# A change to a kernel

A Trainium2 kernel in raw Bass. Each change is traced through the code before it is run; then its result is given, and at the end why.

## The inputs

The reference program's inputs, by name, type and shape:

~~~text
x: float32 [6250, 256]
src: int32 [206250]
dst: int32 [206250]
L0_gnn_W: float32 [256, 256]
L0_gnn_attn_l: float32 [4, 64]
L0_gnn_attn_r: float32 [4, 64]
L0_gnn_bias: float32 [256]
L0_mix_Wq: float32 [256, 256]
L0_mix_bq: float32 [256]
L0_mix_Wk: float32 [256, 256]
L0_mix_bk: float32 [256]
L0_mix_Wv: float32 [256, 256]
L0_mix_bv: float32 [256]
L0_mix_Wo: float32 [256, 256]
L0_mix_bo: float32 [256]
L0_mix_W1: float32 [256, 1024]
L0_mix_b1: float32 [1024]
L0_mix_W2: float32 [1024, 256]
L0_mix_b2: float32 [256]
L0_mix_ln1_g: float32 [256]
L0_mix_ln1_b: float32 [256]
L0_mix_ln2_g: float32 [256]
L0_mix_ln2_b: float32 [256]
L0_ffn_router_w1: float32 [256, 128]
L0_ffn_router_b1: float32 [128]
L0_ffn_router_w2: float32 [128, 6]
L0_ffn_router_b2: float32 [6]
L0_ffn_expert_w1: float32 [6, 256, 256]
L0_ffn_expert_b1: float32 [6, 256]
L0_ffn_expert_w2: float32 [6, 256, 256]
L0_ffn_expert_b2: float32 [6, 256]
L0_ffn_expert_w3: float32 [6, 256, 256]
L0_ffn_expert_b3: float32 [6, 256]
~~~

## The kernel

This version passes the check below. Parts that the changes do not touch are left out, as marked.

~~~python
from contextlib import ExitStack
import concourse.bass as bass
from concourse import mybir
N, D, E, H, HD = 6250, 256, 206250, 4, 64
P = 125
NT = N // P
TE = 128
PAIR = 2
NP = -(-E // (TE * PAIR))
EPAD = NP * PAIR * TE
BATCH = 4
BODY = 4
SLOTS = BATCH * BODY
SB = BATCH // PAIR
ROUNDS = -(-(NP + NT) * PAIR // SLOTS)
CH = -(-(ROUNDS * SLOTS // PAIR + 4) // 128)
ROW = D + H
NCB = NT + 1
MH, MD = 8, 32
FF = 1024
RH = 128
NE = 6
MT = 2
NJ = NT // MT
EPS = 1e-5
AU = 5
HALF = NP // 2
KV_ROUNDS = NT // 2
KLOADS = 4
WLOADS = 23
WEXT_LINKS = 8
PACK = 64
NPACK = (CH * 128 - 2) // 4
BATCHES = ROUNDS * BODY
DEPTH = 4
assert N == NT * P and NP == 2 * HALF and NT % AU == 0 and KV_ROUNDS + NT + DEPTH - 1 < ROUNDS and BODY == 4
class Chain:
    def __init__(self, engine, semaphore):
        self.engine, self.semaphore, self.base, self.n = engine, semaphore, 0, 0
    def start(self, base):
        self.base, self.n = base, 0
    def __call__(self, instruction):
        self.n += 1
        instruction.then_inc(self.semaphore, 1)
        self.engine.wait_ge(self.semaphore, self.base + self.n)
def unpack(packed, digit):
    value = packed // PACK ** digit if digit else packed
    return (value % PACK if digit < 3 else value).with_bounds(min_val=0, max_val=NT)
def past(engine, semaphore, value):
    if not isinstance(value, int) or value > 0:
        engine.wait_ge(semaphore, value)
def gps_layer(nc, x, src, dst, gW, attn_l, attn_r, gbias, Wq, bq, Wk, bk, Wv, bv, Wo, bo, W1, b1, W2, b2,
# ... lines 53 to 55 left out
    ALU = mybir.AluOpType
    ACT = mybir.ActivationFunctionType
    AX = mybir.AxisListType.X
    ds = bass.ds
    feat_d = nc.dram_tensor("feat_d", (N, ROW), fp32, kind="Internal").ap()
    xn_d = nc.dram_tensor("xn_d", (N, D), fp32, kind="Internal").ap()
    xT_d = nc.dram_tensor("xT_d", (NT * 128, 2 * P), fp32, kind="Internal").ap()
    xx_d = nc.dram_tensor("xx_d", (N, D), fp32, kind="Internal").ap()
    base_d = nc.dram_tensor("base_d", (N, D), fp32, kind="Internal").ap()
    blk_d = nc.dram_tensor("blk_d", (1, CH * 128), i32, kind="Internal").ap()
# ... lines 66 to 68 left out
    with ctx:
        def sb(name, shape, dt=fp32, where=ctx):
            return where.enter_context(nc.sbuf_tensor(name, shape, dt))
        def sem(name):
            return ctx.enter_context(nc.semaphore(name))
# ... lines 74 to 92 left out
        hid = sb("hid", [128, 2, 2, MT * P])
        hs = sb("hs", [128, 2, 2, 2, 2, MT * P], half)
        sb("unused", [128, 3 * NE * 2 * D - (4 + 16) * MT * P])
        wext = sb("wext", [128, 2, D + 2 * H], fp32, edge)
# ... lines 97 to 109 left out
        kvbd = sb("kvbd", [128, 2, 128 + H], fp32, edge)
        first = sb("first", [1, NP], i32, tables)
        pos = sb("pos", [1, 2, NP], fp32, tables)
        step = sb("step", [128, CH], fp32, tables)
# ... lines 114 to 122 left out
        G = sb("G", [128, SLOTS, ROW], fp32, edge)
        idx = sb("idx", [128, SLOTS], i32, edge)
        S = sb("S", [128, BODY, BATCH, P], fp32, edge)
        ST = sb("ST", [128, 2, BATCH * TE], bf16, edge)
# ... lines 127 to 161 left out
        mb = sb("mb", [P, MT, D], fp32, experts)
        mx = sb("mx", [P, 2, MT, D], fp32, experts)
        mf = sb("mf", [P, MT, D], fp32, experts)
        me = sb("me", [P, MT, D], fp32, experts)
# ... lines 166 to 173 left out
        bank = [ctx.enter_context(nc.psum_tensor(f"bank{i}", [128, 512], fp32)) for i in range(8)]
# ... lines 175 to 296 left out
        m_h2l = sem("m_h2l")
        m_o = sem("m_o")
        m_oa = sem("m_oa")
        m_st = sem("m_st")
        m_ch = sem("m_ch")
        block = ctx.enter_context(nc.Block())
        def settle(engine):
            engine.sem_inc(s_turn, 1)
        @block.sync
        def _(sp):
            with nc.allow_non_contiguous_dma("first destination of each pair, biases by partition"):
                sp.dma_start(first[:, :], dst2[:, 0:1].rearrange("t e -> e t")).then_inc(s_first, 16)
            gl = [(wext[:, :, 0:D], gW.rearrange("(c p) n -> p c n", p=128)),
                  (lr[:, 0, :], attn_l.rearrange("h d -> (h d)").partition_broadcast(128)),
# ... lines 311 to 313 left out
            def load_x(t, u):
                sp.dma_start(xin[:, u, :], x[ds(t * P, P), :]).then_inc(s_xin[u], 16)
# ... lines 316 to 322 left out
            def store_xn(i, u):
                t = i * AU + u
                sp.wait_ge(s_xn, t + 1)
                sp.dma_start(xn_d[ds(t * P, P), :], xn[:, u, :]).then_inc(s_xns[u], 16)
                sp.wait_ge(s_xs, t + 1)
                sp.dma_start(xx_d[ds(t * P, P), :], xs[:, u, :]).then_inc(s_xss[u], 16)
# ... lines 329 to 349 left out
            nl = [(bqc[:, :], bq.rearrange("(c p) -> p c", p=128)),
# ... lines 351 to 353 left out
                  (eb2c[:, :, :], eb2.rearrange("e (c p) -> p e c", p=128))]
            assert len(wl) + len(nl) == WLOADS and len(kl) == KLOADS
            for to, of in kl:
                sp.dma_start(to, of).then_inc(s_kload, 16)
# ... lines 358 to 372 left out
            def load_xm(m):
                past(sp, s_pq, m)
                sp.dma_start(xm[:, 0, :], xT_d[ds(m * 128, 128), :]).then_inc(s_xm, 16)
            def load_xr(m):
                past(sp, s_res, m)
                sp.dma_start(xr[:, :], xn_d[ds(m * P, P), :]).then_inc(s_xr, 16)
            def load_xo(m):
                past(sp, s_o, m)
                sp.dma_start(xo[:, :], xx_d[ds(m * P, P), :]).then_inc(s_xo, 16)
            def store_base(m):
                sp.wait_ge(s_o, m + 1)
                sp.dma_start(base_d[ds(m * P, P), :], ob[:, :]).then_inc(s_os, 16)
# ... lines 385 to 403 left out
            def load_base(j):
                sp.wait_ge(m_x, j)
                sp.dma_start(mb[:, :, :], base_d[ds(j * MT * P, MT * P), :].rearrange("(s p) n -> p s n", p=P)
                             ).then_inc(m_b, 16)
            def store_out(j):
                sp.wait_ge(m_oa, MT * NE * (j + 1))
                sp.dma_start(out[ds(j * MT * P, MT * P), :].rearrange("(s p) n -> p s n", p=P), mx[:, 1, :, :]
                             ).then_inc(m_st, 16)
            sp.wait_ge(s_acc, SB * (BATCHES + 1))
# ... lines 413 to 421 left out
        def _(pool):
# ... lines 423 to 434 left out
            def edge_rows(c):
                if c >= 2:
                    pool.wait_ge(s_tf, c - 1)
                at_pair = bass.IndirectOffsetOnAxis(ap=tpi[:, 0, c:c + 1], axis=0)
                pool.indirect_dma_start(sg[:, c % 2, :], None, src2, at_pair).then_inc(s_tg[c % 2], 16)
                pool.indirect_dma_start(dg[:, c % 2, :], None, dst2, at_pair).then_inc(s_tg[c % 2], 16)
# ... lines 441 to 451 left out
            def gather(bt, k):
                pool.wait_ge(s_idx[bt], k + 1)
                settle(pool)
                for j in range(bt * BATCH, (bt + 1) * BATCH):
                    pool.indirect_dma_start(G[:, j, :], None, feat_d,
                                            bass.IndirectOffsetOnAxis(ap=idx[:, j:j + 1], axis=0)
                                            ).then_inc(s_g[bt], 16)
# ... lines 459 to 478 left out
            def rows_before_experts(j):
# ... lines 480 to 485 left out
                pool.wait_ge(m_b, (j + 1) * 16)
                past(pool, m_oa, (j - 1) * (NE * MT) + MT)
                for s in range(MT):
                    last = pool.tensor_tensor(mx[:, 0, s, :], mf[:, s, :], mb[:, s, :], ALU.add)
                last.then_inc(m_x, 1)
            pool.wait_ge(m_rc, 1)
# ... lines 492 to 498 left out
        def _(act):
            def deviations(i):
                act.wait_ge(s_mv, i + 1)
                act.activation(rstd[:, 0, :], mv[:, :, 1], ACT.Sqrt, bias=eps[0:P, :]).then_inc(s_sd, 1)
            def block_T(i, u):
                t = i * AU + u
                act.wait_ge(s_xt, t + 1)
                past(act, s_xts[u], i * 32)
                act.activation(xT[:, u, :], bank[4 + u % 2][:, 0:2 * P], ACT.Copy).then_inc(s_xte, 1)
                act.wait_ge(s_xte, t + 1)
                act.dma_start(xT_d[ds(t * 128, 128), :], xT[:, u, :]).then_inc(s_xts[u], 16)
            def features(i, u):
                t = i * AU + u
                act.wait_ge(s_f, t + 1)
                act.activation(nodes[:, ds(t, 1), :].rearrange("p t h -> p (t h)"),
                               bank[6 + u % 2][0:P, D:ROW + H], ACT.Copy)
                act.activation(fe[:, u, :], bank[6 + u % 2][0:P, 0:ROW], ACT.Copy).then_inc(s_fe, 1)
                act.wait_ge(s_fe, t + 1)
                act.dma_start(feat_d[ds(t * P, P), :], fe[:, u, :]).then_inc(s_xts[u], 16)
            def first_round(i, last):
                block_T(i, 0)
                for u in range(AU):
                    if u + 1 < AU:
                        block_T(i, u + 1)
                    elif not last:
                        deviations(i + 1)
                    features(i, u)
# ... lines 526 to 530 left out
            def indices(bt, k):
                act.activation(idx[:, bt * BATCH:(bt + 1) * BATCH],
                               srct[:, ds(k * (SLOTS // PAIR) + bt * SB, SB), :].rearrange("p s u -> p (s u)"),
                               ACT.Copy).then_inc(s_idx[bt], 1)
            def transposes_out(n, par):
                act.wait_ge(s_st, n + 1)
                act.activation(ST[0:P, par, :], bank[0][0:P, :], ACT.Copy).then_inc(s_ste, 1)
            def edge_weights(n, bt):
                act.wait_ge(s_arg, n + 1)
                act.activation(G[:, bt * BATCH:(bt + 1) * BATCH, D:ROW], arg[:, 2, :, :], ACT.Exp
                               ).then_inc(s_w, 1)
# ... lines 542 to 548 left out
            def edges(k, bt, last=False):
                n = k * BODY + bt
                if not last or bt + 2 < BODY:
                    act.wait_ge(s_er, n + 1)
                    transposes_out(n + 2, bt % 2)
                if not last or bt + 1 < BODY:
                    edge_weights(n + 1, (bt + 1) % BODY)
                if not last:
                    indices((bt + 1) % BODY, k + 1 + (bt + 1) // BODY)
            def keys(i, u):
                act.wait_ge(s_km, i * 2 + u + 1)
                act.activation(ke[:, u, :], ke[:, u, :], ACT.Exp).then_inc(s_ke, 1)
# ... lines 561 to 569 left out
            def queries_in(m):
                act.wait_ge(s_pq, m + 1)
                past(act, s_pa, m)
                for c in range(2):
                    last = act.activation(qb[:, c, :], bank[7][:, c * P:(c + 1) * P], ACT.Identity,
                                          bias=bqc[:, c:c + 1])
                last.then_inc(s_qb, 1)
            def queries_exp(m):
                act.wait_ge(s_qm, m + 1)
                act.activation(qe[:, :, :], qe[:, :, :], ACT.Exp).then_inc(s_qe, 1)
            def attention_T(m):
                act.wait_ge(s_pT, m + 1)
                past(act, s_po, m)
                act.activation(aT[:, :, :].rearrange("p c n -> p (c n)"), bank[4][:, 0:2 * P], ACT.Copy
                               ).then_inc(s_aT, 1)
            def deviation(i, blocks):
                if 1 in blocks:
                    act.wait_ge(s_mv1, i)
                if 3 in blocks:
                    act.wait_ge(s_mv2, i - 2)
                act.activation(zs[:, 20:22], zs[:, 17:20:2], ACT.Sqrt, bias=eps[0:P, :]).then_inc(s_sdm, 1)
            def norm_T(m):
                act.wait_ge(s_fy, m + 1)
                past(act, s_fh, m * 2)
                act.activation(yT[:, :, :].rearrange("p c n -> p (c n)"), bank[4][:, 0:2 * P], ACT.Copy
                               ).then_inc(s_yT, 1)
            def keep_norm(m):
                act.wait_ge(s_y, m + 1)
                past(act, s_r2, m)
                act.activation(y[:, 1, :], y[:, 0, :], ACT.Copy).then_inc(s_yc, 1)
            def hidden(m, half):
                act.wait_ge(s_fh, m * 2 + half + 1)
                past(act, s_fw if half else s_fa, m)
                for c in range(4):
                    ch = half * 4 + c
                    last = act.activation(hT[:, ch, :], bank[6 + half][:, c * P:(c + 1) * P], ACT.Relu,
                                          bias=b1c[:, ch:ch + 1])
                last.then_inc(s_h, 1)
# ... lines 608 to 639 left out
            def elu_exp(j, s):
                act.wait_ge(m_em, j * MT + s + 1)
                act.activation(me[:, s, :], me[:, s, :], ACT.Exp).then_inc(m_ee, 1)
            def row_deviations(j):
                act.wait_ge(m_mv, j + 1)
                act.activation(mw[:, :, 1, 0:1], mw[:, :, 0, 1:2], ACT.Sqrt, bias=eps[0:P, :]).then_inc(m_sd, 1)
            def rows_T(j):
                act.wait_ge(m_fT, j + 1)
                past(act, m_cl, j)
                act.activation(mfT[:, :, :].rearrange("p c n -> p (c n)"), bank[0][:, 0:2 * MT * P],
                               ACT.Copy).then_inc(m_fe, 1)
            def router_hidden(j):
                act.wait_ge(m_r, j + 1)
                act.activation(mrh[:, :], bank[1][:, 0:MT * P], ACT.Relu, bias=rb1c[:, :]).then_inc(m_rr, 1)
            def router_exps(j):
                act.wait_ge(m_lm, j + 1)
                act.activation(mw[:, :, 3, 0:NE], mw[:, :, 2, 0:NE], ACT.Exp).then_inc(m_le, 1)
            def top_exps(j):
                act.wait_ge(m_d, j + 1)
                act.activation(mw[:, :, 8, 0:1], mw[:, :, 7, 0:1], ACT.Exp).then_inc(m_de, 1)
            def weights_T(j):
                act.wait_ge(m_wT, j + 1)
                past(act, m_bb, j)
                act.activation(wtT[:, :, :], bank[2][0:NE, 128:128 + MT * P].rearrange("p (s n) -> p s n", s=MT),
                               ACT.Copy).then_inc(m_we, 1)
            def place(j):
                act.wait_ge(m_fe, j + 1)
                past(act, m_h1, j * NE)
                act.activation(ms[:, 0, :, :], mfT[:, :, :], ACT.Copy).then_inc(m_c, 1)
            def relus(j, e, layer):
                done, at_bank, bias, done_r, done_l = (
                    (m_h1, 3, eb1c, m_h1r, m_h1l), (m_h2, 4, eb2c, m_h2r, m_h2l))[layer]
                act.wait_ge(done, j * NE + e + 1)
                past(act, done_l, j * NE + e)
                for to in (hid[:, layer, :, :], hs[:, layer, e % 2, 0, :, :]):
                    for c in range(2):
                        last = act.activation(to[:, c, :], bank[at_bank][:, c * MT * P:(c + 1) * MT * P],
                                              ACT.Relu, bias=bias[:, e, c:c + 1])
                last.then_inc(done_r, 1)
            def tile_of_experts(j, ahead):
                for e in range(NE):
                    if e + 1 < NE:
                        relus(j, e + 1, 0)
                    elif ahead:
                        relus(j + 1, 0, 0)
                    if ahead:
                        if e == 3:
                            rows_T(j + 1)
                        if e == 4:
                            place(j + 1)
                    relus(j, e, 1)
                    if e == 0:
                        top_exps(j)
                        if ahead:
                            for s in range(MT):
                                elu_exp(j + 1, s)
                    if e == 2:
                        weights_T(j)
                        if ahead:
                            row_deviations(j + 1)
                    if ahead:
                        if e == 3:
                            router_hidden(j + 1)
                        if e == 5:
                            router_exps(j + 1)
            def weights_high(e):
                for layer, w in enumerate((x1, x2, x3)):
                    act.activation(xh[layer][:, e, :, :], w[:, e, :, :], ACT.Copy).then_inc(m_xh, 1)
# ... lines 708 to 725 left out
        def _(dve):
# ... lines 727 to 740 left out
            dve.wait_ge(s_first, 16)
            tab(dve.tensor_copy(pos[:, 0, :], first[:, :]))
            tab(dve.tensor_scalar(pos[:, 0, :], pos[:, 0, :], 0.5, 1.0 / P, ALU.add, ALU.mult))
            tab(dve.tensor_scalar(first[:, :], pos[:, 0, :], -0.5, None, ALU.add))
            dve.wait_ge(s_const, 5)
            dve.tensor_tensor(pos[:, 0, :], first[:, :], pos[:, 1, :], ALU.add).then_inc(s_pos, 1)
            dve.wait_ge(s_tpe, 1)
            for c in range(CH):
# ... lines 749 to 818 left out
            def one_hots(n, ring):
                columns = dstt[:, ds(n * SB, SB), :].rearrange("p s u -> p (s u)")
                dve.tensor_tensor(S[:, ring, :, :], iota[:, :].unsqueeze(1).to_broadcast([128, BATCH, P]),
                                  columns.unsqueeze(2).to_broadcast([128, BATCH, P]), ALU.is_equal
                                  ).then_inc(s_S, 1)
            def packed(pair):
                return dve.value_load(pack[0:1, 0, ds(pair, 1)], min_val=0, max_val=PACK ** 4 - 1)
            def add_sums(n, blocks):
                for q, b in enumerate(blocks):
                    dve.wait_ge(s_sum, n * SB + q + 1)
                    if not isinstance(n, int) or n * SB + q > 0:
                        dve.wait_ge(s_acc, n * SB + q)
                    dve.tensor_tensor(acc[:, ds(b * ROW, ROW)], bank[2 + q][0:P, 0:ROW],
                                      acc[:, ds(b * ROW, ROW)], ALU.add).then_inc(s_acc, 1)
# ... lines 833 to 844 left out
            def messages(n, bt):
                slots = G[:, bt * BATCH:(bt + 1) * BATCH, :]
                dve.wait_ge(s_w, n + 1)
                features = slots[:, :, 0:D].rearrange("p j (h d) -> p j h d", h=H)
                dve.tensor_tensor(features, features,
                                  slots[:, :, D:ROW].unsqueeze(3).to_broadcast([128, BATCH, H, HD]), ALU.mult
                                  ).then_inc(s_msg, 1)
            ahead = {}
            def edges(k, bt, last=False):
# ... lines 854 to 856 left out
                add_sums(n, [unpack(ahead[0], bt % 2 * SB + q) for q in range(SB)])
                more = not last or bt + 1 < BODY
                if more:
                    exponents(n + 1, (bt + 1) % BODY, k + 1 + (bt + 1) // BODY)
                if not last or bt + 3 < BODY:
                    dve.wait_ge(s_sum, n * SB + SB)
                    one_hots(n + 3, (bt + 3) % BODY)
# ... lines 864 to 869 left out
            for digit in (2, 1, 0):
                for which in range(2):
                    more = digits[which][:, :, 3] if digit == 2 else packf[:, which, :]
                    pch(dve.scalar_tensor_tensor(out=packf[:, which, :], in0=more, scalar=float(PACK),
                                                 in1=digits[which][:, :, digit], op0=ALU.mult, op1=ALU.add))
# ... lines 875 to 884 left out
            def keys_in(i, u):
                m = i * 2 + u
                dve.wait_ge(s_kmm[u], i + 1)
                dve.wait_ge(s_ka[u], i)
                kch.start(m)
                dve.tensor_tensor(vb[:, u, :, 0:128], bank[4][0:P, D:2 * D].rearrange("p (c n) -> p c n", c=2),
                                  rows[0:P, BV, :].rearrange("p (c n) -> p c n", c=2), ALU.add)
                kch(dve.tensor_tensor(kb[:, u, :], bank[4][0:P, 0:D], rows[0:P, BK, :], ALU.add))
                dve.tensor_scalar(ke[:, u, :], kb[:, u, :], 0.0, None, ALU.min).then_inc(s_km, 1)
            def keys_phi(i, u):
                dve.wait_ge(s_ke, i * 2 + u + 1)
                dve.scalar_tensor_tensor(out=kb[:, u, :], in0=kb[:, u, :], scalar=0.0, in1=ke[:, u, :],
                                         op0=ALU.max, op1=ALU.add).then_inc(s_kp, 1)
# ... lines 898 to 916 left out
            def queries_low(m):
                dve.wait_ge(s_qb, m + 1)
                dve.tensor_scalar(qe[:, :, :], qb[:, :, :], 0.0, None, ALU.min).then_inc(s_qm, 1)
            def queries_phi(m):
                dve.wait_ge(s_qe, m + 1)
                dve.scalar_tensor_tensor(out=qb[:, :, :], in0=qb[:, :, :], scalar=0.0, in1=qe[:, :, :],
                                         op0=ALU.max, op1=ALU.add).then_inc(s_qp, 1)
# ... lines 924 to 926 left out
                both = bank[5][0:P, 0:2 * (128 + H)].rearrange("p (c n) -> p c n", c=2)
                z = zs[:, 0:2 * H]
                mch.start(m * 2)
                mch(dve.tensor_scalar(z.rearrange("p (c h) -> p c h", c=2), both[:, :, 128:128 + H], 1e-6, None,
                                      ALU.add))
                mch(dve.reciprocal(z, z))
                dve.tensor_tensor(at[:, :].rearrange("p (c h d) -> p c h d", c=2, h=H),
                                  both[:, :, 0:128].rearrange("p c (h d) -> p c h d", h=H),
                                  z.rearrange("p (c h) -> p c h", c=2).unsqueeze(3).to_broadcast([P, 2, H, MD]),
                                  ALU.mult).then_inc(s_at, 1)
            rch = [Chain(dve, s_rch), Chain(dve, s_r2ch)]
            def moments(k, m, bias, column, mean_var):
                if k == 1:
                    dve.wait_ge(s_r2, m + 1)
                rch[k].start(m * 2)
                rch[k](dve.tensor_tensor(res[:, k, :], res[:, k, :], rows[0:P, bias, :], ALU.add))
                rch[k](dve.bn_stats(zs[:, 32 + 8 * k:38 + 8 * k], res[:, k, :]))
                settle(dve)
                dve.bn_aggr(zs[:, column:column + 2], zs[:, 32 + 8 * k:38 + 8 * k]).then_inc(mean_var, 1)
            nln = [Chain(dve, s_lch), Chain(dve, s_l2ch)]
            def reciprocals(i):
                dve.wait_ge(s_sdm, i)
                dve.reciprocal(zs[:, 22:24], zs[:, 20:22]).then_inc(s_rs, 1)
                dve.wait_ge(s_rs, i + 1)
            def norm(k, m, gain, shift, to):
                mean = 16 + 2 * k
                nln[k].start(m)
                nln[k](dve.scalar_tensor_tensor(out=res[:, k, :], in0=res[:, k, :], scalar=zs[:, mean:mean + 1],
                                                in1=rows[0:P, gain, :], op0=ALU.subtract, op1=ALU.mult))
                return dve.scalar_tensor_tensor(out=to, in0=res[:, k, :], scalar=zs[:, 22 + k:23 + k],
                                                in1=rows[0:P, shift, :], op0=ALU.mult, op1=ALU.add)
            def first_residual(m):
                dve.wait_ge(s_po, m + 1)
                dve.wait_ge(s_xr, (m + 1) * 16)
                dve.tensor_tensor(res[:, 0, :], bank[5][0:P, 0:D], xr[:, :], ALU.add).then_inc(s_res, 1)
                dve.wait_ge(s_res, m + 1)
                moments(0, m, BO, 16, s_mv1)
            def first_norm(m):
                past(dve, s_fy, m)
                past(dve, s_yc, m)
                norm(0, m, G1, E1, y[:, 0, :]).then_inc(s_y, 1)
            def second_residual(m):
                dve.wait_ge(s_fw, m + 1)
                dve.wait_ge(s_yc, m + 1)
                past(dve, s_o, m)
                dve.tensor_tensor(res[:, 1, :], bank[6][0:P, 0:D], y[:, 1, :], ALU.add).then_inc(s_r2, 1)
            och = Chain(dve, s_och)
            def result(m):
                past(dve, s_os, m * 16)
                och.start(m)
                och(norm(1, m, G2, E2, ob[:, :]))
                dve.wait_ge(s_xo, (m + 1) * 16)
                dve.tensor_tensor(ob[:, :], ob[:, :], xo[:, :], ALU.add).then_inc(s_o, 1)
            def mixer_round(i, blocks=range(DEPTH)):
                k = i + KV_ROUNDS
                edges(k, 0)
                if 3 in blocks:
                    moments(1, i - 3, B2, 18, s_mv2)
                edges(k, 1)
                if 0 in blocks:
                    queries_low(i)
                if 1 in blocks:
                    first_residual(i - 1)
                edges(k, 2)
                if 0 in blocks:
                    queries_phi(i)
                if 1 in blocks or 3 in blocks:
                    reciprocals(i)
                if 1 in blocks:
                    first_norm(i - 1)
                edges(k, 3)
                if 0 in blocks:
                    attention(i)
                if 3 in blocks:
                    result(i - 3)
                if 2 in blocks:
                    second_residual(i - 2)
            for i in range(DEPTH - 1):
                mixer_round(i, range(i + 1))
            with dve.Fori(DEPTH - 1, NT) as i:
                mixer_round(i)
            for i in range(NT, NT + DEPTH - 1):
                mixer_round(i, range(i - NT + 1, DEPTH))
            with dve.Fori(KV_ROUNDS + NT + DEPTH - 1, ROUNDS - 1) as k:
                for bt in range(BODY):
                    edges(k, bt)
            for bt in range(BODY):
                edges(ROUNDS - 1, bt, last=True)
            rest = packed(BATCHES // 2)
            add_sums(BATCHES, [unpack(rest, q) for q in range(SB)])
            mc = Chain(dve, m_ch)
            def row_moments(j):
                dve.wait_ge(m_x, j + 1)
                for s in range(MT):
                    mc(dve.bn_stats(mw[:, s, 10, 0:6], mx[:, 0, s, :]))
                settle(dve)
                for s in range(MT):
                    last = dve.bn_aggr(mw[:, s, 0, 0:2], mw[:, s, 10, 0:6])
                last.then_inc(m_mv, 1)
            def norm_rows(j):
                dve.wait_ge(m_sd, j + 1)
                mc(dve.reciprocal(mw[:, :, 1, 1:2], mw[:, :, 1, 0:1]))
                for s in range(MT):
                    last = dve.tensor_scalar(mf[:, s, :], mx[:, 0, s, :], mw[:, s, 0, 0:1], mw[:, s, 1, 1:2],
                                             ALU.subtract, ALU.mult)
                last.then_inc(m_f, 1)
            def logits_low(j):
                dve.wait_ge(m_l, j + 1)
                logits = bank[2][0:P, 0:MT * 8].rearrange("p (s n) -> p s n", s=MT)[:, :, 0:NE]
                mc(dve.tensor_tensor(mw[:, :, 2, 0:NE], logits,
                                     rb2r[0:P, :].unsqueeze(1).to_broadcast([P, MT, NE]), ALU.add))
                mc(dve.tensor_reduce(mw[:, :, 1, 2:3].rearrange("p s n -> p (s n)"), mw[:, :, 2, 0:NE], AX, ALU.max))
                dve.tensor_tensor(mw[:, :, 2, 0:NE], mw[:, :, 2, 0:NE],
                                  mw[:, :, 1, 2:3].to_broadcast([P, MT, NE]), ALU.subtract).then_inc(m_lm, 1)
            def top_two(j):
                dve.wait_ge(m_le, j + 1)
                mc(dve.tensor_reduce(mw[:, :, 1, 3:4].rearrange("p s n -> p (s n)"), mw[:, :, 3, 0:NE], AX, ALU.add))
                mc(dve.reciprocal(mw[:, :, 1, 4:5], mw[:, :, 1, 3:4]))
                mc(dve.tensor_tensor(mw[:, :, 3, 0:NE], mw[:, :, 3, 0:NE],
                                     mw[:, :, 1, 4:5].to_broadcast([P, MT, NE]), ALU.mult))
                for s in range(MT):
                    settle(dve)
                    mc(dve.max(mw[:, s, 4, :], mw[:, s, 3, :]))
                    settle(dve)
                    mc(dve.max_index(mi[:, s, :], mw[:, s, 4, :], mw[:, s, 3, :]))
                dve.tensor_tensor(mw[:, :, 7, 0:1], mw[:, :, 4, 1:2], mw[:, :, 4, 0:1], ALU.subtract
                                  ).then_inc(m_d, 1)
            def routing_weights(j):
                dve.wait_ge(m_de, j + 1)
                mc(dve.tensor_copy(mw[:, :, 5, :], mi[:, :, :]))
                mc(dve.tensor_scalar(mw[:, :, 8, 1:2], mw[:, :, 8, 0:1], 1.0, None, ALU.add))
                mc(dve.reciprocal(mw[:, :, 8, 2:3], mw[:, :, 8, 1:2]))
                mc(dve.tensor_tensor(mw[:, :, 8, 3:4], mw[:, :, 8, 0:1], mw[:, :, 8, 2:3], ALU.mult))
                for s in range(MT):
                    for r in range(2):
                        mc(dve.tensor_scalar(mw[:, s, 11 + r, 0:NE], iota[0:P, 0:NE], mw[:, s, 5, r:r + 1],
                                             mw[:, s, 8, 2 + r:3 + r], ALU.is_equal, ALU.mult))
                past(dve, m_wT, j)
                dve.tensor_tensor(wt[:, :, :], mw[:, :, 11, 0:NE], mw[:, :, 12, 0:NE], ALU.add).then_inc(m_wt, 1)
                dve.wait_ge(m_wt, j + 1)
            def add_biases(j):
                dve.wait_ge(m_bb, j + 1)
                dve.wait_ge(m_oa, (j * NE + 3) * MT)
                dve.tensor_tensor(mx[:, 1, :, :].rearrange("p s n -> p (s n)"),
                                  mx[:, 1, :, :].rearrange("p s n -> p (s n)"), bank[7][0:P, 0:MT * D], ALU.add
                                  ).then_inc(m_s, 1)
                dve.wait_ge(m_s, j + 1)
            def add_expert(j, e):
                if e == 0:
                    past(dve, m_st, j * 16)
                for s in range(MT):
                    dve.wait_ge(m_o, (j * NE + e) * MT + s + 1)
                    if e >= 1:
                        dve.wait_ge(m_oa, (j * NE + e - 1) * MT + s + 1)
                    dve.scalar_tensor_tensor(out=mx[:, 1, s, :], in0=bank[5 + s][0:P, 0:D],
                                             scalar=wt[:, s, e:e + 1], in1=mx[:, 1 if e else 0, s, :],
                                             op0=ALU.mult, op1=ALU.add).then_inc(m_oa, 1)
            def rows_low(j):
                dve.wait_ge(m_c, j + 1)
                dve.tensor_tensor(ms[:, 1, :, :], mfT[:, :, :], ms[:, 0, :, :], ALU.subtract).then_inc(m_cl, 1)
            def hidden_low(j, e, layer):
                dve.wait_ge((m_h1r, m_h2r)[layer], j * NE + e + 1)
                dve.tensor_tensor(hs[:, layer, e % 2, 1, :, :], hid[:, layer, :, :], hs[:, layer, e % 2, 0, :, :],
                                  ALU.subtract).then_inc((m_h1l, m_h2l)[layer], 1)
            def weights_low(e):
                for layer, w in enumerate((x1, x2, x3)):
                    dve.wait_ge(m_xh, e * 3 + layer + 1)
                    dve.tensor_tensor(xl[layer][:, e, :, :], w[:, e, :, :], xh[layer][:, e, :, :], ALU.subtract
                                      ).then_inc(m_xl, 1)
            def tile_of_experts(j, ahead, first=False):
                for e in range(NE):
                    if e + 1 < NE:
                        hidden_low(j, e + 1, 0)
                    elif ahead:
                        hidden_low(j + 1, 0, 0)
                    if ahead and e == 4:
                        rows_low(j + 1)
                    hidden_low(j, e, 1)
                    if e == 0:
                        top_two(j)
                        if not first:
                            add_expert(j - 1, NE - 1)
                    if e == 1:
                        routing_weights(j)
                    if e == 4:
                        add_biases(j)
                    if ahead:
                        if e == 2:
                            row_moments(j + 1)
                        if e == 5:
                            logits_low(j + 1)
                    if e >= 1:
                        add_expert(j, e - 1)
                    if ahead and e == 2:
                        norm_rows(j + 1)
            dve.wait_ge(s_acc, SB * (BATCHES + 1))
            sums_of_weights = acc[:, :].rearrange("p (t n) -> p t n", n=ROW)[:, 0:NT, D:ROW]
            mc(dve.tensor_scalar(sums_of_weights, sums_of_weights, 1e-37, None, ALU.max))
            dve.reciprocal(sums_of_weights, sums_of_weights).then_inc(m_rc, 1)
            mc(dve.memset(mw[:, :, 3, :], -1.0))
            for e in range(2):
                weights_low(e)
            row_moments(0)
            norm_rows(0)
            for e in range(2, NE):
                weights_low(e)
            rows_low(0)
            logits_low(0)
            hidden_low(0, 0, 0)
            before = mc.n
            tile_of_experts(0, True, first=True)
            links = mc.n - before
            with dve.Fori(1, NJ - 1) as j:
                mc.start(before + j * links)
                tile_of_experts(j, True)
            mc.start(before + (NJ - 1) * links)
            tile_of_experts(NJ - 1, False)
            add_expert(NJ - 1, NE - 1)
        @block.tensor
        def _(pe):
            pe.wait_ge(s_vconst, 1)
            pe.wait_ge(s_const, 5)
            pe.wait_ge(s_pos, 1)
            for b in range(2):
                last = pe.matmul(bank[b][:, 0:HALF], ones[0:1, :], pos[:, 0, b * HALF:(b + 1) * HALF],
                                 start=True, stop=True)
            last.then_inc(s_tpe, 1)
            pe.wait_ge(s_tab, WEXT_LINKS)
            def block_T(i, u):
                t = i * AU + u
                pe.wait_ge(s_xn, t + 1)
                pe.wait_ge(s_xte, t - 1 if u >= 2 else i * AU)
                for c in range(2):
                    last = pe.transpose(bank[4 + u % 2][:, c * P:(c + 1) * P], xn[:, u, c * 128:(c + 1) * 128],
                                        ident[0:P, 0:P])
                last.then_inc(s_xt, 1)
            with pe.Fori(0, NT // AU) as i:
                block_T(i, 0)
                for u in range(AU):
                    t = i * AU + u
                    if u + 1 < AU:
                        block_T(i, u + 1)
                    pe.wait_ge(s_xte, t + 1)
                    pe.wait_ge(s_fe, t - 1 if u >= 2 else i * AU)
                    for c in range(2):
                        last = pe.matmul(bank[6 + u % 2][0:P, 0:ROW + H], xT[:, u, c * P:(c + 1) * P], wext[:, c, :],
                                         start=(c == 0), stop=(c == 1))
                    last.then_inc(s_f, 1)
            for c in range(CH):
                pe.wait_ge(s_tf, c + 1)
                if c >= 2:
                    pe.wait_ge(s_tc, c - 1)
                for n, rows_ in enumerate((sf, df)):
                    for u in range(PAIR):
                        q = n * PAIR + u
                        last = pe.transpose(bank[2 + c % 2][:, q * 128:(q + 1) * 128],
                                            rows_[:, u * TE:(u + 1) * TE], ident[:, :])
                last.then_inc(s_tt, 1)
            pe.wait_ge(s_gm, 1)
            pe.transpose(bank[2][0:H, 0:P], gmax[0:P, 0:H], ident[0:P, 0:P]).then_inc(s_gm, 1)
            pe.wait_ge(s_gm, 3)
            pe.matmul(bank[2][0:P, 256:256 + H], ones[0:H, 0:P], gmax[0:H, 8:8 + H], start=True, stop=True
                      ).then_inc(s_gm, 1)
            def transposes(n, ring):
                pe.wait_ge(s_S, n + 1)
                for j in range(BATCH):
                    last = pe.transpose(bank[0][0:P, j * TE:(j + 1) * TE], S[:, ring, j, :], ident[:, :])
                last.then_inc(s_st, 1)
            def packed(pair):
                return pe.value_load(pack[0:1, 1, ds(pair, 1)], min_val=0, max_val=PACK ** 4 - 1)
            def logits(n, par, blocks):
                pe.wait_ge(s_ste, n + 1)
                for q, b in enumerate(blocks):
                    for j in range(q * PAIR, (q + 1) * PAIR):
                        for part in range(3):
                            last = pe.matmul(bank[1][:, j * 2 * H:(j + 1) * 2 * H],
                                             ST[0:P, par, j * TE:(j + 1) * TE],
                                             nodep[:, part, ds(b * (2 * H), 2 * H)],
                                             start=(part == 0), stop=(part == 2))
                last.then_inc(s_er, 1)
            ahead = {}
            def edges(k, bt, last=False, beside=()):
                n = k * BODY + bt
                if not last or bt + 1 < BODY:
                    pe.wait_ge(s_arg, n + 1)
                    if bt == 0:
                        now = packed(k * 2)
                    else:
                        now = ahead[0]
                    logits(n + 1, (bt + 1) % 2, [unpack(now, (bt + 1) % 2 * SB + q) for q in range(SB)])
                if not last or bt + 2 < BODY:
                    pe.wait_ge(s_ste, n + 2)
                    transposes(n + 2, (bt + 2) % BODY)
                for product, *which in beside:
                    product(*which)
                if bt == 0 or (bt == 2 and not last):
                    ahead[0] = packed(k * 2 + bt // 2 + 1)
                pe.wait_ge(s_msg, n + 1)
                for q in range(SB):
                    pe.wait_ge(s_acc, n * SB + q + 1)
                    for u in range(PAIR):
                        j = q * PAIR + u
                        done = pe.matmul(bank[2 + q][0:P, 0:ROW], S[:, bt, j, :], G[:, bt * BATCH + j, :],
                                         start=(u == 0), stop=(u == PAIR - 1))
                    done.then_inc(s_sum, 1)
            pe.wait_ge(s_nt, 1)
            transposes(0, 0)
            pe.wait_ge(s_blk, 32)
            pe.wait_ge(s_pack, 7)
            blocks_0 = packed(0)
            logits(0, 0, [unpack(blocks_0, q) for q in range(SB)])
            pe.wait_ge(s_ste, 1)
            transposes(1, 1)
            for q in range(SB):
                pe.matmul(bank[2 + q][0:P, 0:ROW], zero[:, 0:P], zero[:, :], start=True, stop=True
                          ).then_inc(s_sum, 1)
            pe.wait_ge(s_kload, 16 * KLOADS)
            for c in range(2):
                pe.matmul(bank[5 + c][:, 0:129], zero[:, 0:128], zero[:, 0:129], start=True, stop=False)
            def keys_values(i, u):
                pe.wait_ge(s_kx[u], (i + 1) * 16)
                pe.wait_ge(s_km, i * 2 + u)
                for c in range(2):
                    last = pe.matmul(bank[4][0:P, :], xm[:, u, c * P:(c + 1) * P], wkv[:, c, :],
                                     start=(c == 0), stop=(c == 1))
                last.then_inc(s_kmm[u], 1)
            def add_kv(i, u):
                pe.wait_ge(s_kp, i * 2 + u + 1)
                for c in range(2):
                    last = pe.matmul(bank[5 + c][:, 0:129], kb[:, u, c * 128:(c + 1) * 128], vb[:, u, c, :],
                                     start=False, stop=False)
                last.then_inc(s_ka[u], 1)
            with pe.Fori(0, KV_ROUNDS) as i:
                edges(i, 0, beside=[(keys_values, i, 0)])
                edges(i, 1, beside=[(add_kv, i, 0)])
                edges(i, 2, beside=[(keys_values, i, 1)])
                edges(i, 3, beside=[(add_kv, i, 1)])
            for c in range(2):
                last = pe.matmul(bank[5 + c][:, 0:129], zero[:, 0:128], zero[:, 0:129], start=False, stop=True)
            last.then_inc(s_kv, 1)
            def queries(m):
                pe.wait_ge(s_xm, (m + 1) * 16)
                past(pe, s_h, m * 2 - 4)
                for o in range(2):
                    for c in range(2):
                        last = pe.matmul(bank[7][:, o * P:(o + 1) * P], wq[:, c, o * 128:(o + 1) * 128],
                                         xm[:, 0, c * P:(c + 1) * P], start=(c == 0), stop=(c == 1))
                last.then_inc(s_pq, 1)
            def attend(m):
                pe.wait_ge(s_qp, m + 1)
                past(pe, s_res, m)
                for c in range(2):
                    last = pe.matmul(bank[5][0:P, c * (128 + H):(c + 1) * (128 + H)], qb[:, c, :], kvbd[:, c, :],
                                     start=True, stop=True)
                last.then_inc(s_pa, 1)
            def attention_T(m):
                pe.wait_ge(s_at, m + 1)
                past(pe, s_yT, m)
                for c in range(2):
                    last = pe.transpose(bank[4][:, c * P:(c + 1) * P], at[:, c * 128:(c + 1) * 128],
                                        ident[0:P, 0:P])
                last.then_inc(s_pT, 1)
            def project(m):
                pe.wait_ge(s_aT, m + 1)
                for c in range(2):
                    last = pe.matmul(bank[5][0:P, 0:D], aT[:, c, :], wo[:, c, :], start=(c == 0), stop=(c == 1))
                last.then_inc(s_po, 1)
            def norm_T(m):
                pe.wait_ge(s_y, m + 1)
                for c in range(2):
                    last = pe.transpose(bank[4][:, c * P:(c + 1) * P], y[:, 0, c * 128:(c + 1) * 128],
                                        ident[0:P, 0:P])
                last.then_inc(s_fy, 1)
            def hidden(m, half, newest):
                pe.wait_ge(s_yT, m + 1)
                if half == 0:
                    past(pe, s_r2, m)
                elif newest is not None:
                    pe.wait_ge(s_qb, newest + 1)
                for c4 in range(4):
                    f = (half * 4 + c4) * 128
                    for c in range(2):
                        last = pe.matmul(bank[6 + half][:, c4 * P:(c4 + 1) * P], w1[:, c, f:f + 128], yT[:, c, :],
                                         start=(c == 0), stop=(c == 1))
                last.then_inc(s_fh, 1)
            def second_layer(m, half):
                pe.wait_ge(s_h, m * 2 + half + 1)
                for f in range(half * 4, half * 4 + 4):
                    last = pe.matmul(bank[6][0:P, 0:D], hT[:, f, :], w2[:, f, :], start=(f == 0), stop=(f == 7))
                last.then_inc(s_fw if half else s_fa, 1)
            def mixer_round(i, blocks=range(DEPTH)):
                k = i + KV_ROUNDS
                beside = [[] for _ in range(BODY)]
                if 1 in blocks:
                    beside[0] += [(attention_T, i - 1)]
                    beside[1] += [(project, i - 1)]
                if 2 in blocks:
                    beside[0] += [(hidden, i - 2, 0, None)]
                    beside[1] += [(second_layer, i - 2, 0)]
                    beside[2] += [(hidden, i - 2, 1, i if 0 in blocks else None)]
                if 0 in blocks:
                    beside[1] = [(queries, i)] + beside[1]
                if 2 in blocks:
                    beside[3] += [(second_layer, i - 2, 1)]
                if 0 in blocks:
                    beside[3] += [(attend, i)]
                if 1 in blocks:
                    beside[3] += [(norm_T, i - 1)]
                for bt in range(BODY):
                    edges(k, bt, beside=beside[bt])
            pe.wait_ge(s_kbd, 1)
            pe.wait_ge(s_wload, 16 * WLOADS)
            for i in range(DEPTH - 1):
                mixer_round(i, range(i + 1))
            with pe.Fori(DEPTH - 1, NT) as i:
                mixer_round(i)
            for i in range(NT, NT + DEPTH - 1):
                mixer_round(i, range(i - NT + 1, DEPTH))
            with pe.Fori(KV_ROUNDS + NT + DEPTH - 1, ROUNDS - 1) as k:
                for bt in range(BODY):
                    edges(k, bt)
            for bt in range(BODY):
                edges(ROUNDS - 1, bt, last=True)
            def rows_T(j):
                pe.wait_ge(m_f, j + 1)
                past(pe, m_c, j)
                for s in range(MT):
                    for c in range(2):
                        last = pe.transpose(bank[0][:, c * MT * P + s * P:c * MT * P + (s + 1) * P],
                                            mf[:, s, c * 128:(c + 1) * 128], ident[0:P, 0:P])
                last.then_inc(m_fT, 1)
            def router_1(j):
                pe.wait_ge(m_fe, j + 1)
                for c in range(2):
                    last = pe.matmul(bank[1][:, 0:MT * P], r1[:, c, :], mfT[:, c, :], start=(c == 0), stop=(c == 1))
                last.then_inc(m_r, 1)
            def router_2(j):
                pe.wait_ge(m_rr, j + 1)
                past(pe, m_we, j)
                for s in range(MT):
                    last = pe.matmul(bank[2][0:P, s * 8:s * 8 + NE], mrh[:, s * P:(s + 1) * P], r2[:, :],
                                     start=True, stop=True)
                last.then_inc(m_l, 1)
            def weights_T(j):
                pe.wait_ge(m_wt, j + 1)
                for s in range(MT):
                    last = pe.transpose(bank[2][0:NE, 128 + s * P:128 + (s + 1) * P], wt[:, s, :],
                                        ident[0:P, 0:P])
                last.then_inc(m_wT, 1)
            def biases(j):
                pe.wait_ge(m_we, j + 1)
                past(pe, m_s, j)
                for s in range(MT):
                    last = pe.matmul(bank[7][0:P, s * D:(s + 1) * D], wtT[:, s, :], e3b[:, :], start=True, stop=True)
                last.then_inc(m_bb, 1)
            def hidden_layer(out_bank, w, e, parts, low, low_count, done):
                pe.wait_ge(low, low_count)
                products = [(p, part, c) for p, part in ((xh[w], 0), (xl[w], 0), (xh[w], 1)) for c in range(2)]
                for o in range(2):
                    for n, (p, part, c) in enumerate(products):
                        last = pe.matmul(bank[out_bank][:, o * MT * P:(o + 1) * MT * P],
                                         p[:, e, c, o * 128:(o + 1) * 128], parts[:, part, c, :],
                                         start=(n == 0), stop=(n == len(products) - 1))
                last.then_inc(done, 1)
            def layer_1(j, e):
                pe.wait_ge(m_c, j + 1)
                past(pe, m_h1r, j * NE + e)
                hidden_layer(3, 0, e, ms, m_cl, j + 1, m_h1)
            def layer_2(j, e):
                pe.wait_ge(m_h1r, j * NE + e + 1)
                past(pe, m_h2r, j * NE + e)
                hidden_layer(4, 1, e, hs[:, 0, e % 2, :, :, :], m_h1l, j * NE + e + 1, m_h2)
            def layer_3(j, e):
                pe.wait_ge(m_h2r, j * NE + e + 1)
                pe.wait_ge(m_h2l, j * NE + e + 1)
                for s in range(MT):
                    if e >= 1:
                        pe.wait_ge(m_oa, (j * NE + e - 1) * MT + s + 1)
                    else:
                        past(pe, m_oa, j * (NE * MT))
                    products = [(w, part, c) for w, part in ((xh[2], 0), (xl[2], 0), (xh[2], 1)) for c in range(2)]
                    for n, (w, part, c) in enumerate(products):
                        last = pe.matmul(bank[5 + s][0:P, 0:D], hs[:, 1, e % 2, part, c, s * P:(s + 1) * P],
                                         w[:, e, c, :], start=(n == 0), stop=(n == len(products) - 1))
                    last.then_inc(m_o, 1)
            def tile_of_experts(j, ahead, first=False):
                for e in range(NE):
                    if e + 1 < NE:
                        layer_1(j, e + 1)
                    elif ahead:
                        layer_1(j + 1, 0)
                    if ahead and e == 3:
                        rows_T(j + 1)
                    layer_2(j, e)
                    if e == 3:
                        biases(j)
                    if e >= 1:
                        layer_3(j, e - 1)
                    elif not first:
                        layer_3(j - 1, NE - 1)
                    if e == 2:
                        weights_T(j)
                    if ahead:
                        if e == 3:
                            router_1(j + 1)
                        if e == 4:
                            router_2(j + 1)
            pe.wait_ge(s_os, 16 * NT)
            rows_T(0)
            router_1(0)
            router_2(0)
            pe.wait_ge(m_xl, 3 * NE)
            layer_1(0, 0)
            tile_of_experts(0, True, first=True)
            with pe.Fori(1, NJ - 1) as j:
                tile_of_experts(j, True)
            tile_of_experts(NJ - 1, False)
            layer_3(NJ - 1, NE - 1)
_INS = ['x', 'src', 'dst', 'L0_gnn_W', 'L0_gnn_attn_l', 'L0_gnn_attn_r', 'L0_gnn_bias', 'L0_mix_Wq', 'L0_mix_bq',
        'L0_mix_Wk', 'L0_mix_bk', 'L0_mix_Wv', 'L0_mix_bv', 'L0_mix_Wo', 'L0_mix_bo', 'L0_mix_W1', 'L0_mix_b1',
        'L0_mix_W2', 'L0_mix_b2', 'L0_mix_ln1_g', 'L0_mix_ln1_b', 'L0_mix_ln2_g', 'L0_mix_ln2_b',
        'L0_ffn_router_w1', 'L0_ffn_router_b1', 'L0_ffn_router_w2', 'L0_ffn_router_b2', 'L0_ffn_expert_w1',
        'L0_ffn_expert_b1', 'L0_ffn_expert_w2', 'L0_ffn_expert_b2', 'L0_ffn_expert_w3', 'L0_ffn_expert_b3']
def kernel(**inputs):
    import numpy as np
    import concourse.bacc as bacc
    from concourse import mybir as _mybir
    from concourse.bass_utils import run_bass_kernel_spmd
    nc = bacc.Bacc("TRN2", target_bir_lowering=False, num_devices=1)
    arrays, args = {}, []
    for name in _INS:
        a = np.ascontiguousarray(inputs[name])
        if name in ('src', 'dst'):
            pad = np.full(EPAD - E, 0 if name == 'src' else N, a.dtype)
            a = np.concatenate([a, pad])
        arrays[f"in_{name}"] = a
        args.append(nc.dram_tensor(f"in_{name}", a.shape, _mybir.dt.from_np(a.dtype), kind="ExternalInput").ap())
    args.append(nc.dram_tensor("out_x", (N, D), _mybir.dt.float32, kind="ExternalOutput").ap())
    gps_layer(nc, *args)
    r = run_bass_kernel_spmd(nc, [arrays], core_ids=[0])
    return r.results[0]["out_x"]
~~~

## The check

Each version is built for the chip and then run in the instruction-level simulator with its race detector on. The run must end, and the outputs must be finite and agree with the reference within bounds. A version can fail by a data race, a semaphore race, a deadlock, NaN or inf, wrong values, a read of memory that it has not written, or a refusal by the build. The simulator fills memory that was never written with NaN and refuses most reads of bytes that still belong to an earlier tile.

## Change 1, to the kernel above

~~~diff
--- before.py
+++ after.py
@@ -1078,7 +1078,7 @@
                     dve.wait_ge(m_o, (j * NE + e) * MT + s + 1)
                     if e >= 1:
                         dve.wait_ge(m_oa, (j * NE + e - 1) * MT + s + 1)
-                    dve.scalar_tensor_tensor(out=mx[:, 1, s, :], in0=bank[5 + s][0:P, 0:D],
+                    dve.scalar_tensor_tensor(out=mx[:, 1, s, :], in0=bank[5 + e % 2][0:P, s * D:(s + 1) * D],
                                              scalar=wt[:, s, e:e + 1], in1=mx[:, 1 if e else 0, s, :],
                                              op0=ALU.mult, op1=ALU.add).then_inc(m_oa, 1)
             def rows_low(j):
@@ -1101,13 +1101,13 @@
                         hidden_low(j + 1, 0, 0)
                     if ahead and e == 4:
                         rows_low(j + 1)
-                    hidden_low(j, e, 1)
                     if e == 0:
                         top_two(j)
-                        if not first:
-                            add_expert(j - 1, NE - 1)
                     if e == 1:
                         routing_weights(j)
+                    hidden_low(j, e, 1)
+                    if e == 0 and not first:
+                        add_expert(j - 1, NE - 1)
                     if e == 4:
                         add_biases(j)
                     if ahead:
@@ -1399,14 +1399,11 @@
             def layer_3(j, e):
                 pe.wait_ge(m_h2r, j * NE + e + 1)
                 pe.wait_ge(m_h2l, j * NE + e + 1)
-                for s in range(MT):
-                    if e >= 1:
-                        pe.wait_ge(m_oa, (j * NE + e - 1) * MT + s + 1)
-                    else:
-                        past(pe, m_oa, j * (NE * MT))
+                past(pe, m_oa, (j * NE + e - 1) * MT)
+                for s in range(MT):
                     products = [(w, part, c) for w, part in ((xh[2], 0), (xl[2], 0), (xh[2], 1)) for c in range(2)]
                     for n, (w, part, c) in enumerate(products):
-                        last = pe.matmul(bank[5 + s][0:P, 0:D], hs[:, 1, e % 2, part, c, s * P:(s + 1) * P],
+                        last = pe.matmul(bank[5 + e % 2][0:P, s * D:(s + 1) * D], hs[:, 1, e % 2, part, c, s * P:(s + 1) * P],
                                          w[:, e, c, :], start=(n == 0), stop=(n == len(products) - 1))
                     last.then_inc(m_o, 1)
             def tile_of_experts(j, ahead, first=False):
@@ -1415,9 +1412,9 @@
                         layer_1(j, e + 1)
                     elif ahead:
                         layer_1(j + 1, 0)
+                    layer_2(j, e)
                     if ahead and e == 3:
                         rows_T(j + 1)
-                    layer_2(j, e)
                     if e == 3:
                         biases(j)
                     if e >= 1:
~~~

### Trace

1. Hunks in order.
 - DVE `add_expert`: `in0` moves from `bank[5 + s][0:P, 0:D]` to `bank[5 + e % 2][0:P, s * D:(s + 1) * D]`. Semaphores m_o and m_oa.
 - DVE `tile_of_experts`: `hidden_low(j, e, 1)` now follows `top_two` and `routing_weights`; `add_expert(j - 1, NE - 1)` follows it.
 - PE `layer_3`: the per-s waits on m_oa become one `past(pe, m_oa, (j * NE + e - 1) * MT)`; the output moves to the same slices as above.
 - PE `tile_of_experts`: `layer_2(j, e)` now precedes `rows_T(j + 1)`, which writes bank 0.

2. Shapes. D = 256 fp32, so s = 0 occupies columns 0 to 255 and s = 1 columns 256 to 511. Together they fill 512 fp32, exactly one 2 KiB bank. Each matmul writes 256 columns in one bank, on partitions 0 to 124. The DVE instruction still has one PSUM tensor input, with `mx` and `wt` in SBUF. Operands are legal.

3. Reuse across experts. Let g = j*6 + e. NE is even, so e % 2 is the parity of g, and bank 5 + g%2 was last read by the adds of g-2. Those leave m_oa at (g-1)*2.
 - g = 0: value -2, skipped. g = 1: value 0, skipped. Neither bank has an expert product to lose yet.
 - g = 2: wait for 2, which is both adds of g = 0.
 - j = 1, e = 0 (g = 6): wait for 10, both adds of g = 4.
 - g = 449, the last (NJ = 25... checked next): wait for (g-1)*2.
 The count covers the whole earlier use of the bank.

4. Correction to step 3: NT = 6250/125 = 50 and NJ = 25, so the last g is 149 and its wait is for 296, the adds up to g = 147. The conclusion on reuse between experts stands.

5. Do the accumulation bits survive two groups in one bank? The Trainium skill's PSUM page says a first matmul with its flag set clears bits, not data, over the whole bank in the quadrants it writes. Group s = 0 runs its six products to `stop` before s = 1 begins, so no group is open when the clear comes. Values stay right here.

6. What orders the reading of one half against the writing of the other half in the same expert? PE, for one g:
 - s = 0: six matmuls into columns 0:256 of bank 5 + e%2, then `last.then_inc(m_o, 1)`, bringing m_o to 2g+1.
 - s = 1: six matmuls into columns 256:512 of the same bank, then m_o goes to 2g+2. No wait stands between the two passes.
 DVE, for s = 0: `dve.wait_ge(m_o, (j * NE + e) * MT + s + 1)`, that is m_o >= 2g+1, which is met when only the first half is done. Then it reads `bank[5 + e % 2][0:P, 0:256]`.

7. With numbers, g = 2 (j = 0, e = 2): PE waits for m_oa >= 2, writes bank 5 columns 0:256, raises m_o to 5, and goes straight on to bank 5 columns 256:512. DVE with s = 0 needs m_o >= 5 and m_oa >= 3, then reads bank 5. Nothing makes DVE wait for m_o = 6, and nothing makes PE wait for m_oa = 5. A PE write and a DVE read of bank 5, on the same four quadrants, are therefore unordered.

8. Do the disjoint columns close this? No. The PSUM page states that two engines on one bank and quadrant at once raise a collision, whether they touch the same bytes or disjoint columns, with reads returning wrong data; its rule is to guard by bank and quadrant. In the old code s = 0 and s = 1 sat in banks 5 and 6, so the early read was of another bank.

9. Could another DVE wait put the read after s = 1 anyway? The steps before `add_expert(j, e - 1)` at iteration e include `hidden_low(j, e, 1)`, which waits for m_h2r of g+1. That follows `layer_2(j, e)`, which PE issues before `layer_3(j, e - 1)`. So this wait says nothing about layer_3's end. The m_oa wait concerns earlier adds of DVE itself. At e = 4, `add_biases` waits for m_bb from `biases`, issued at e == 3, before layer_3 of expert 3. None covers the pass of s = 1. The window stays open for every expert.

10. Does the file order bank mates elsewhere? `router_2` writes bank 2 columns 0:16 after `past(pe, m_we, j)`, which is ACT's read of columns 128 onward in that bank. That wait orders disjoint columns of one bank, exactly what layer_3 now lacks.

11. DVE reordering: can it deadlock? `top_two(j)` needs m_le from `router_exps(j)`, issued by ACT at e = 5 of the tile before. `routing_weights(j)` at e = 1 needs m_de from `top_exps(j)`, which ACT issues after `relus(j, 0, 1)`; that needs m_h2 from `layer_2(j, 0)` and m_h2l of j*6, already raised. No term needs the moved `hidden_low(j, 1, 1)`. The number of `mc` links per tile is unchanged, so `mc.start` bases hold.

12. PE reordering at e = 3: `layer_2(j, 3)` needs m_h1r and m_h1l at j*6+4 and m_h2r at j*6+3, all from iteration 2 of ACT and DVE. `rows_T(j + 1)` needs m_f from `norm_rows(j + 1)` at DVE e = 2. ACT waits for m_fT before `relus(j, 3, 1)`, and PE reaches rows_T without needing that relu. No cycle appears. rows_before_experts is partly left out; its printed m_oa wait, for tile j+1, needs only `add_expert(j, 0)`.

13. Did the removed per-s m_oa waits guard anything besides PSUM? `hs[:, 1, e % 2]` for g is rewritten by `relus(j, e, 1)` after m_h2 = g+1, and that layer_2 follows layer_3 of g-2 on PE, where the TensorE page says matmuls complete in program order. That guard is independent of m_oa.

14. Weighing: the orders across experts, the flags and the moved calls close, and no deadlock shows. What remains is the unordered sharing of bank 5 + e%2 by PE's s = 1 pass and DVE's s = 0 read. It recurs for every expert. The forecast is that the race detector reports a PSUM bank conflict between them; doubt remains only if it compares bytes and not banks.

Verdict before the run: it fails with a data race (chance of passing: 10 in 100).

### Result

The version failed with a data race.

~~~text
PsumBankConflict: PSUM bank conflict (core 0): DVE READ(bank5) and the earlier PE WRITE(bank5) both use PSUM bank 5, partitions 0-31, and nothing orders them: the earlier instruction is PE instruction #10878 and engine DVE is only synchronized with PE instructions through #10872.
Prior Instruction I-8535 :  PE Matmult out=[dt.float32@bank5_set+256:[[512, 125], [1, 256]]] in=[dt.float32r@x3h_set+256:[[3072, 128], [1, 256]], dt.float32r@hs_set+2875:[[4000, 128], [1, 125]]] start_tensor_calc=False stop_tensor_calc=True tile_size=(128, 128) tile_position=(0, 0)  update:S[m_o]++1
Current Instruction I-4434 : DVE TensorScalarPtr wait:S[m_o]>=1 out=[dt.float32@mx_set+512:[[1024, 125], [1, 256]]] in=[dt.float32@bank5_set:[[512, 125], [1, 256]], dt.float32@wt_set:[[12, 125], [1, 1]], dt.float32@mx_set:[[1024, 125], [1, 256]]] op0=AluOpType.mult reverse0=False op1=AluOpType.add reverse1=False apply_transpose=False is_tensor_scalar_addr=False is_scalar_tensor_tensor=True is_tensor_tensor_scan=False negate_second_output=False  update:S[m_oa]++1
~~~

## Trying a fix

Step 6 found it. The message shows it at g = 0: the DVE read waits for m_o >= 1, while PE #10878 (I-8535) writes bank5 from column 256. DVE has synchronized with PE only through #10872, the end of the s = 0 products, six matmuls earlier.

~~~diff
--- before.py
+++ after.py
@@ -1076,5 +1076,5 @@
                     past(dve, m_st, j * 16)
                 for s in range(MT):
-                    dve.wait_ge(m_o, (j * NE + e) * MT + s + 1)
+                    dve.wait_ge(m_o, (j * NE + e + 1) * MT)
                     if e >= 1:
                         dve.wait_ge(m_oa, (j * NE + e - 1) * MT + s + 1)
~~~

Both adds of expert g now wait for m_o >= 2g+2, so both halves of the bank are written before either is read. The next write of that bank, at g+2, waits for m_oa >= 2g+2, after both reads. PE's layer_3 of g needs adds only through g-2, so the longer wait closes no cycle. The remaining risk is a fault of the moved calls in later tiles, which the first report at g = 0 could hide. Chance of passing: 90 in 100.

The patched version passed the check.

The pass confirms that the second product of an expert was all the read lacked, and shows that no second fault stood behind the first in this check; the patched version was not run on a chip. The patch cures the fault. It gives up the overlap of the s = 0 add with PE's s = 1 pass, which sharing one bank rules out. The rest of the change stays, and no other printed place needs mending.

## Why change 1 failed

The deciding rule stands on the Trainium skill's PSUM page: accesses by different engines must be ordered per bank and quadrant, not per address. Before the change, s chose the bank (`bank[5 + s]`), so the early read was of a bank that PE had finished.

On a chip the PSUM page gives an error notification and wrong data for colliding reads, so an overlap there does harm; not run.

The trace in hindsight. The forecast was right, by the right cause. Steps 6 and 7 decided it. The race showed at the first expert, g = 0, where step 7 worked g = 2.

Step 3 is false in "g = 449, the last": NJ = 25 and NE = 6 make it 149, as step 4 found. Step 10 is false in "writes bank 2 columns 0:16": `s * 8:s * 8 + NE` gives columns 0 to 5 and 8 to 13.

The doubt in step 14, whether the checker compares bytes or banks, is settled for banks. Step 12 touched the partly omitted `rows_before_experts` but used only its printed wait. The patched version kept the moved calls and passed, in line with steps 11 and 12, which found no deadlock.

To carry over. When a change moves two separately signalled PSUM outputs from two banks into one, check that the read of the first half and the matmuls of the second half are ordered one way or the other: the reader waits for those matmuls, or they wait for the read. Disjoint columns of a bank do not make a PE write and a DVE read on the same quadrant safe.
